# A change to a kernel

A Trainium2 kernel in raw Bass. Each change is traced through the code before it is run; then its result is given, and at the end why.

## The inputs

From the reference program:

~~~python
kernel_name = 'mk_lm_tower_d1_tok_ids768_r4_ff0b1b'
~~~

The reference program's inputs, by name, type and shape:

~~~text
x: int32 [8, 256]
L0_tok_emb: float32 [8000, 192]
L0_tok_Wq: float32 [192, 768]
L0_tok_bq: float32 [768]
L0_tok_Wk: float32 [192, 768]
L0_tok_bk: float32 [768]
L0_tok_Wv: float32 [192, 768]
L0_tok_bv: float32 [768]
L0_tok_Wo: float32 [768, 192]
L0_tok_bo: float32 [192]
L0_tok_W1: float32 [192, 768]
L0_tok_b1: float32 [768]
L0_tok_W2: float32 [768, 192]
L0_tok_b2: float32 [192]
L0_tok_ln1_w: float32 [256, 192]
L0_tok_ln1_b: float32 [256, 192]
L0_tok_ln2_w: float32 [256, 192]
L0_tok_ln2_b: float32 [256, 192]
L0_attn_qkv_w: float32 [576, 192]
L0_attn_qkv_b: float32 [576]
L0_attn_proj_w: float32 [192, 192]
L0_attn_proj_b: float32 [192]
L0_attn_q_norm_w: float32 [16]
L0_attn_k_norm_w: float32 [16]
L0_ffn_gamma_in: float32 [192]
L0_ffn_slots1: float32 [8, 16, 192]
L0_ffn_gamma2: float32 [8, 192]
L0_ffn_w_slot2: float32 [8, 192, 768]
L0_ffn_w1: float32 [8, 4, 192, 1024]
L0_ffn_b1: float32 [8, 4, 1024]
L0_ffn_w2: float32 [8, 4, 512, 192]
L0_ffn_b2: float32 [8, 4, 192]
~~~

## The kernel

This version passes the check below. Parts that the changes do not touch are left out, as marked.

~~~python
from contextlib import ExitStack
import numpy as np
import concourse.bass as bass
from concourse import mybir
ALU = mybir.AluOpType
ACT = mybir.ActivationFunctionType
AX = mybir.AxisListType
F32 = mybir.dt.float32
BF16 = mybir.dt.bfloat16
U32 = mybir.dt.uint32
P = 128
BATCH, SEQ, DIM = 8, 256, 192
HALF = DIM // 2
AUG = HALF + 1
TILES = BATCH * SEQ // P
TPS = SEQ // P
TOK_HID = 768
HC = TOK_HID // P
HEADS, HDIM = 12, 16
QUADS, QH = 3, 4
PARTS = 6
KS = PARTS * HDIM
KM = KS + 2 * QH
SUM = HDIM
GROUP = 64
GPS = SEQ // GROUP
NGROUPS = BATCH * GPS
E1, S1, E2 = 8, 16, 4
MEAN = 4
HID = 512
REST = DIM - P
BUFS = 8
EARLY = 4
ROWS = 4
W = 2
WIDE = 4
STEPS = BATCH // W
ROOT = float(DIM) ** 0.5
# ... lines 39 to 43 left out
ds = bass.ds
# ... lines 45 to 50 left out
class Shared:
    def __init__(self):
        self.t = {}
        self.own, self.before = [], []
# ... lines 55 to 57 left out
        self.before, self.before_scope = self.own, self.own_scope
        self.own, self.own_scope = [], ExitStack()
    def stage_semaphore(self, semaphore):
        s = self.own_scope.enter_context(semaphore)
# ... lines 62 to 66 left out
def fold_weights(nc, g):
    g.next_stage()
    with ExitStack() as ctx:
        sb = lambda name, shape, dt=F32: ctx.enter_context(nc.sbuf_tensor(name, shape, dt))
        sem = lambda name: g.stage_semaphore(nc.semaphore(name))
# ... lines 72 to 74 left out
        w1_t = sb("w1_t", [P, HC, DIM + 1])
        wo = sb("wo", [P, HC, DIM])
        w2 = sb("w2", [P, HC, DIM])
# ... lines 78 to 83 stand in the diff
        slots_rn = sb("slots_rn", [P, 1])
        loaded_qk = sem("loaded_qk")
        loaded_v = sem("loaded_v")
# ... lines 87 to 89 left out
        zeroed = sem("zeroed")
# ... lines 91 to 95 left out
        slots_normed = sem("slots_normed")
# ... lines 97 to 113 left out
        def _(pool):
            pool.dma_start(g.ids[:, :], g.d["ids"]).then_inc(g.ids_loaded, 16)
            nc.gpsimd.memset(g.ident[:, :], 0.0).then_inc(ident_zeroed, 1)
            nc.gpsimd.memset(g.average[:, :], 1.0 / MEAN).then_inc(masks_zeroed, 1)
# ... lines 118 to 141 left out
        def _(act):
# ... lines 143 to 145 left out
            act.dma_start(slots_raw[:, :], g.d["slots1"]).then_inc(loaded_slots, 16)
            nc.scalar.preload_act_table_set(EXP_LN)
            act.wait_ge(loaded_slots, 16)
            nc.scalar.activation(slots_sq[:, :], slots_raw[:, :], ACT.Square,
                                 accum_out=slots_ss[:, :]).then_inc(slots_squared, 1)
# ... lines 151 to 155 left out
            nc.scalar.activation(slots_rn[:, :], slots_ln[:, :], ACT.Exp, scale=-0.5).then_inc(slots_rooted, 1)
        @block.tensor
        def _(pe):
# ... lines 159 to 163 left out
                last.then_inc(folded, 1)
            pe.wait_ge(zeroed, 1)
            pe.wait_ge(row_set, 1)
# ... lines 167 to 177 stand in the diff
                    bank = g.ps[2 + 2 * n + c]
                    for j in range(HC):
                        last = nc.tensor.matmul(bank[0:AUG, 0:DIM], lhs[:, j, c * HALF:c * HALF + AUG],
                                                rhs[:, j, :], start=(j == 0), stop=(c == 0 and j == HC - 1))
                    if c == 1:
                        last = nc.tensor.matmul(bank[0:AUG, 0:DIM], last_row[:, :], tail_bias[:, n, :],
# ... lines 184 to 186 left out
        def _(dve):
# ... lines 188 to 192 left out
            nc.vector.memset(last_row[:, :], 0.0).then_inc(zeroed, 1)
            nc.vector.memset(g.mean_all[:, :], 1.0 / P).then_inc(g.consts_set, 1)
            dve.wait_ge(zeroed, 1)
            nc.vector.memset(last_row[:, HALF:AUG], 1.0).then_inc(row_set, 1)
            for s in range(WIDE):
                nc.vector.memset(g.xt[s][HALF:AUG, :, :], 1.0).then_inc(g.ones_set, 1)
# ... lines 199 to 212 stand in the diff
    with ExitStack() as ctx:
        def sb(name, shape, dt=F32):
            return [ctx.enter_context(nc.sbuf_tensor(f"{name}{s}", shape, dt)) for s in range(WIDE)]
        sem = lambda name: g.stage_semaphore(nc.semaphore(name))
# ... lines 217 to 226 left out
        bn = sb("bn", [P, TPS, 6])
        one = lambda name, shape: ctx.enter_context(nc.sbuf_tensor(name, shape, F32))
# ... lines 229 to 239 left out
        def at(i, s, per=1, n=1):
            return (WIDE * i + s) * per + n
# ... lines 242 to 256 left out
        def _(pool):
            pool.wait_ge(g.operands_loaded, 16 * N_OPERANDS)
            nc.gpsimd.tensor_copy(g.ident_b[:, :], g.ident[:, :])
            nc.gpsimd.tensor_tensor(g.qk_weight[:, :], g.t["qk_weights"][:, 0, :], g.t["qk_weights"][:, 1, :],
                                    ALU.mult).then_inc(tok["weight_made"], 1)
# ... lines 262 to 273 left out
            for r in range(2):
                for s in range(2):
                    rows = g.k_t[s][KS:KM, :, :].rearrange("p (q h) n -> p q h n", h=QH)
# ... lines 277 to 292 left out
            def turn(i, ahead):
                for s in range(WIDE):
                    pe.wait_ge(tok["placed"], at(i, s))
                    if ahead:
                        pe.wait_ge(tok["gelued"], WIDE * (i - 1) + s + 1)
                    for c in range(2):
                        for t in range(TPS):
                            last = nc.tensor.transpose(
                                g.ps[2 * s][0:HALF, c * SEQ + t * P:c * SEQ + (t + 1) * P],
                                placed[s][:, t, c * HALF:(c + 1) * HALF], g.ident[:, :])
                    last.then_inc(tok["turned"], 1)
# ... lines 304 to 381 left out
            def root(i, which):
                n = norms(i, which)
                act.wait_ge(tok["var_ready"], n)
                nc.scalar.activation(log_var[:, :], neg_var[:, :], ACT.Ln, bias=g.eps5[:, :], scale=-1.0
                                     ).then_inc(tok["logged"], 1)
                act.wait_ge(tok["logged"], n)
                nc.scalar.activation(rstd[:, :], log_var[:, :], ACT.Exp, scale=-0.5).then_inc(tok["rooted"], 1)
# ... lines 389 to 508 left out
def attention(nc, g):
    g.next_stage()
    QK = 2 * TPS * HEADS
    with ExitStack() as ctx:
        sb = lambda name, shape, dt=F32: ctx.enter_context(nc.sbuf_tensor(name, shape, dt))
        sem = lambda name: g.stage_semaphore(nc.semaphore("att_" + name))
        q_t, k_t, val, ident_b, weight = g.q_t, g.k_t, g.val, g.ident_b, g.qk_weight
        bn = sb("att_bn", [P, TPS, 6])
        mv = sb("att_mv", [P, TPS, 2])
        log_v = sb("att_log", [P, TPS])
# ... lines 519 to 534 left out
        x_t, mixed_t = g.xt[0:2], g.xt[2]
        S = {n: sem(n) for n in (
            "stats", "mean_var", "logged", "rooted", "normed", "x_turned", "x_kept", "qk_made", "v_made",
            "v_kept", "squared", "summed", "rms_logged", "rms_rooted", "scaled", "weighted", "part1",
            "rem1", "part2", "part3", "q_copied", "k_copied", "filled", "fill_kept_v", "fill_kept_s",
            "max_scored", "maxed", "max_hi", "max_rem", "max_lo", "max_turned", "max_kept",
            "scored", "exped", "mixed", "out_kept", "out_turned", "inverted", "divided", "mixed_turned",
# ... lines 542 to 842 left out
        def _(dve):
# ... lines 844 to 941 left out
            def keep_max(n, s, q):
                count = QUADS * n + q
# ... lines 944 to 957 left out
            def add(n):
# ... lines 959 to 963 left out
            def body(n, s, first=False, stat=True, make=True, fill=True):
# ... lines 965 to 1001 left out
        def _(pool):
            def weigh(n):
                for t in range(TPS):
                    pool.wait_ge(S["scaled"], 2 * n + t + 1)
                    q_part = qk[:, 2 * t * HEADS:(2 * t + 1) * HEADS, :]
                    nc.gpsimd.tensor_tensor(q_part, q_part,
                                            weight[:, :].unsqueeze(1).broadcast_to((P, HEADS, HDIM)), ALU.mult
                                            ).then_inc(S["weighted"], 1)
# ... lines 1010 to 1012 left out
            def body(n, s, first=False, stat=True, make=True, fill=True):
                if make:
                    weigh(n + 2)
            schedule(pool, prologue, body, lambda n, s: None)
# ... lines 1017 to 1267 stand in the diff
                load_slot2(sp, g, 0, s)
            for n in range(EARLY):
                load_expert(sp, g, n)
# ... lines 1271 to 1279 stand in the diff
def load_expert(sp, g, n):
    b = n % BUFS
    sp.dma_start(g.w1[b][:, :], g.d["w1"][n // E2, n % E2]).then_inc(g.w1_loaded[b], 16)
    sp.dma_start(g.w2[b][:, :, :], g.d["w2e"][n // E2, n % E2]).then_inc(g.w2_loaded[b], 16)
def second_slots(nc, g):
    g.next_stage()
    with ExitStack() as ctx:
        def sb(name, shape, dt=F32):
            return [ctx.enter_context(nc.sbuf_tensor(f"ss_{name}{s}", shape, dt)) for s in range(W)]
        sem = lambda name: g.stage_semaphore(nc.semaphore("ss_" + name))
        mean_k = sb("mean_k", [HALF, 2, P])
        square = sb("square", [P, DIM])
        ss = sb("ss", [P, E2])
        log_s = sb("log_s", [P, E2])
        factor = sb("factor", [P, E2])
        se = sb("se", [P, E2, DIM])
        weight, loaded = g.w_slot2, g.w_slot2_loaded
        S = {n: [sem(f"{n}{s}") for s in range(W)] for n in (
            "means", "made", "squared", "logged", "rooted", "normed", "turned", "kept_v", "kept_s")}
# ... lines 1299 to 1321 left out
        def _(pe):
# ... lines 1323 to 1332 left out
            def turn(i, s):
                pe.wait_ge(S["normed"][s], i + 1)
                pe.wait_ge(S["kept_v"][s], i)
                pe.wait_ge(S["kept_s"][s], i)
                for c in range(2):
                    for e in range(E2):
                        last = nc.tensor.transpose(g.ps[4 * s + 2 + c][0:HALF, e * P:(e + 1) * P],
                                                   se[s][:, e, c * HALF:(c + 1) * HALF], g.ident[:, :])
                last.then_inc(S["turned"][s], 1)
# ... lines 1342 to 1348 left out
        def _(act):
            def root(i, s):
                act.wait_ge(S["made"][s], i + 1)
                for e in range(E2):
                    act.wait_ge(S["squared"][s], E2 * i + e)
                    nc.scalar.activation(square[s][:, :],
                                         g.ps[4 * s + e // 2][:, (e % 2) * DIM:(e % 2 + 1) * DIM], ACT.Square,
                                         accum_out=ss[s][:, e:e + 1]).then_inc(S["squared"][s], 1)
                act.wait_ge(S["squared"][s], E2 * (i + 1))
                nc.scalar.activation(log_s[s][:, :], ss[s][:, :], ACT.Ln, scale=1.0 / DIM,
                                     bias=g.eps_dim[:, :]).then_inc(S["logged"][s], 1)
                act.wait_ge(S["logged"][s], i + 1)
                nc.scalar.activation(factor[s][:, :], log_s[s][:, :], ACT.Exp, scale=-0.5
                                     ).then_inc(S["rooted"][s], 1)
            def keep(i, s):
                act.wait_ge(S["turned"][s], i + 1)
                nc.scalar.nop(nofuse=True)
                nc.scalar.copy(dest(i, s, 1), source(s, 1)).then_inc(S["kept_s"][s], 1)
# ... lines 1367 to 1376 left out
            def keep(i, s):
                dve.wait_ge(S["turned"][s], i + 1)
                nc.vector.nop(nofuse=True)
                nc.vector.tensor_copy(dest(i, s, 0), source(s, 0)).then_inc(S["kept_v"][s], 1)
# ... lines 1381 to 1390 left out
        def sb(name, shape, dt=F32):
            return [ctx.enter_context(nc.sbuf_tensor(f"sd_{name}{s}", shape, dt)) for s in range(W)]
        sem = lambda name: g.stage_semaphore(nc.semaphore("sd_" + name))
        yn = sb("yn", [P, GPS, DIM])
        yn_t = [w[:, :, 0:GPS * P] for w in g.w_slot2]
        logits = sb("logits", [P, GPS, P])
# ... lines 1397 to 1402 left out
        comb = sb("comb", [P, GPS, P])
        disp_t = sb("disp_t", [P, GPS, P])
        disp = sb("disp", [P, GPS, P])
        S = {n: sem(n) for n in (
            "yn_turned", "yn_kept_s", "yn_kept_v", "logits_made", "masked", "row_maxed",
            "row_exped", "row_inverted", "combined", "logits_turned", "col_maxed", "col_exped",
            "col_inverted", "dispatched", "disp_turned", "disp_kept", "weights_made", "weights_kept",
            "inputs_kept_s", "inputs_kept_v")}
        fetched = [sem(f"fetched{s}") for s in range(W)]
        inputs_made = [sem(f"inputs_made{s}") for s in range(W)]
        at = lambda i, s, per=1: (W * i + s + 1) * per
# ... lines 1414 to 1568 left out
        def sb(name, shape, dt=F32):
            return [ctx.enter_context(nc.sbuf_tensor(f"ex_{name}{u}", shape, dt)) for u in range(2)]
# ... lines 1571 to 1573 left out
        rows = [ctx.enter_context(nc.sbuf_tensor(f"ex_rows{u}", [P, DIM], F32)) for u in range(ROWS)]
        g.w1 += [ctx.enter_context(nc.sbuf_tensor(f"w1_{b}", [P, 3 * HID], F32)) for b in range(EARLY, BUFS)]
        g.w2 += [ctx.enter_context(nc.sbuf_tensor(f"w2_{b}", [P, HID // P, DIM], F32)) for b in range(EARLY, BUFS)]
        S = {n: sem(n) for n in ("hidden", "gelued", "acted", "made", "kept")}
# ... lines 1578 to 1653 left out
            def keep(n):
                dve.wait_ge(S["made"], n + 1)
                if n >= ROWS:
                    dve.wait_ge(written[n % ROWS], 16 * (n // ROWS))
                nc.vector.tensor_copy(rows[n % ROWS][:, :], out_bank(n)[:, 0:DIM]).then_inc(S["kept"], 1)
# ... lines 1659 to 1667 left out
def combine(nc, g):
    g.next_stage()
    with ExitStack() as ctx:
        def sb(name, shape, dt=F32):
            return [ctx.enter_context(nc.sbuf_tensor(f"co_{name}{s}", shape, dt)) for s in range(WIDE)]
        sem = lambda name: g.stage_semaphore(nc.semaphore("co_" + name))
        rows = sb("rows", [P, GPS, DIM])
        mix = sb("mix", [P, SEQ])
        final = sb("final", [P, TPS, DIM])
        S = {n: sem(n) for n in ("biased_even", "biased_odd", "fetched", "added")}
        mixed = [sem(f"mixed{s}") for s in range(WIDE)]
        stored = [sem(f"stored{s}") for s in range(WIDE)]
        at = lambda i, s: WIDE * i + s + 1
# ... lines 1681 to 1725 left out
        def _(sp):
            g.clear_before(sp)
            with sp.Fori(0, BATCH // WIDE) as i:
                for s in range(WIDE):
                    sp.wait_ge(S["added"], at(i, s))
                    sp.dma_start(g.out[:, ds((WIDE * i + s) * TPS, TPS), :], final[s][:, :, :]
                                 ).then_inc(stored[s], 16)
            for s in range(WIDE):
                sp.wait_ge(stored[s], 16 * BATCH // WIDE)
def tower(nc, d, out):
    g = Shared()
    g.d, g.out = d, out
    with ExitStack() as ctx:
        sb = lambda name, shape, dt=F32: ctx.enter_context(nc.sbuf_tensor(name, shape, dt))
        sem = lambda name: ctx.enter_context(nc.semaphore(name))
        g.psum = ctx.enter_context(nc.psum_tensor("banks", [P, 8, 512], F32))
        g.ps = [g.psum[:, n, :] for n in range(8)]
        g.h = sb("h", [P, TILES, DIM])
        g.ident = sb("ident", [P, P])
        g.average = sb("average", [P, P // MEAN])
# ... lines 1746 to 1752 stand in the diff
        g.w2_loaded = [sem(f"w2_loaded{b}") for b in range(BUFS)]
        g.scratch = nc.dram_tensor("rows_scratch", (E1, E2, P, DIM), F32, kind="Internal").ap()
        g.ids_loaded, g.gathered, g.operands_loaded = sem("ids_loaded"), sem("gathered"), sem("operands_loaded")
        g.ident_made, g.masks_made, g.consts_set = sem("ident_made"), sem("masks_made"), sem("consts_set")
        g.folds_ready, g.ones_set = sem("folds_ready"), sem("ones_set")
        def operands(scope, names):
            for n in names:
                g.t[n] = scope.enter_context(nc.sbuf_tensor(n + "_sb", list(d[n].shape), F32))[
# ... lines 1761 to 1781 left out
        g.yn = sb("yn_all", [P, NGROUPS, DIM])
        g.w_slot2 = [sb(f"w_slot2_{s}", [HALF, 2, E2 * DIM]) for s in range(W)]
        g.w_slot2_loaded = [sem(f"w_slot2_loaded{s}") for s in range(W)]
        g.comb_t = sb("comb_t", [P, BATCH * SEQ])
        g.means_t = sb("means_t", [HALF, 2, E1, NGROUPS, MEAN])
# ... lines 1787 to 1845 left out
~~~

## The check

Each version is built for the chip and then run in the instruction-level simulator with its race detector on. The run must end, and the outputs must be finite and agree with the reference within bounds. A version can fail by a data race, a semaphore race, a deadlock, NaN or inf, wrong values, a read of memory that it has not written, or a refusal by the build. The simulator fills memory that was never written with NaN and refuses most reads of bytes that still belong to an earlier tile.

## Change 1, to the kernel above

~~~diff
--- before.py
+++ after.py
@@ -78,6 +78,7 @@
         tail_bias = sb("tail_bias", [1, 2, DIM])
         last_row = sb("last_row", [1, AUG])
         slots_raw = sb("slots_raw", [P, DIM])
+        slots_two = sb("slots_two", [P, 2 * DIM])
         slots_sq = sb("slots_sq", [P, DIM])
         slots_ss = sb("slots_ss", [P, 1])
         slots_ln = sb("slots_ln", [P, 1])
@@ -167,11 +168,11 @@
             pe.wait_ge(loaded_bias, 16)
             for n, (lhs, rhs, loaded) in enumerate(((wv_t, wo, loaded_v), (w1_t, w2, loaded_1))):
                 if n == 1:
-                    pe.wait_ge(slots_normed, 1)
+                    pe.wait_ge(slots_normed, 2)
                     pe.wait_ge(g.ident_made, 1)
-                    for c in range(2):
-                        last = nc.tensor.transpose(g.ps[6][0:HALF, c * P:(c + 1) * P],
-                                                   slots_raw[:, c * HALF:(c + 1) * HALF], g.ident[:, :])
+                    for c in range(3):
+                        last = nc.tensor.transpose(g.ps[6][:, c * P:(c + 1) * P],
+                                                   slots_two[:, c * P:(c + 1) * P], g.ident[:, :])
                     last.then_inc(slots_turned, 1)
                 pe.wait_ge(loaded, 32)
                 for c in range(2):
@@ -199,14 +200,15 @@
             for n, fold in enumerate((g.qk_fold, g.vo_fold, g.mlp_fold)):
                 if n == 1:
                     dve.wait_ge(slots_rooted, 1)
-                    nc.vector.tensor_scalar(slots_raw[:, :], slots_raw[:, :], slots_rn[:, :], ROOT, ALU.mult,
-                                            ALU.mult).then_inc(slots_normed, 1)
+                    for c in range(2):
+                        nc.vector.tensor_scalar(slots_two[:, c * DIM:(c + 1) * DIM], slots_raw[:, :], slots_rn[:, :],
+                                                ROOT, ALU.mult, ALU.mult).then_inc(slots_normed, 1)
                 for c in range(2):
                     dve.wait_ge(folded, 2 * n + c + 1)
                     nc.vector.tensor_copy(fold[:, c, :], g.ps[2 * n + c][0:AUG, 0:fold.shape[2]]
                                           ).then_inc(g.folds_ready, 1)
             dve.wait_ge(slots_turned, 1)
-            nc.vector.tensor_copy(g.phi_t[:, :, :], g.ps[6][0:HALF, 0:2 * P].rearrange("p (c n) -> p c n", c=2)
+            nc.vector.tensor_copy(g.phi_t[:, :, :], g.ps[6][:, 0:3 * P].rearrange("p (c n) -> p c n", c=3)
                                   ).then_inc(g.folds_ready, 1)
 def token_mixer(nc, g):
     g.next_stage()
@@ -1017,251 +1019,271 @@
 def first_slots(nc, g):
     g.next_stage()
     with ExitStack() as ctx:
-        def sb(name, shape, dt=F32):
-            return [ctx.enter_context(nc.sbuf_tensor(f"fs_{name}{s}", shape, dt)) for s in range(WIDE)]
+        def sb(name, shape, count):
+            return [ctx.enter_context(nc.sbuf_tensor(f"fs_{name}{s}", shape, F32)) for s in range(count)]
         sem = lambda name: g.stage_semaphore(nc.semaphore("fs_" + name))
-        bn = sb("bn", [P, TPS, 6])
         one = lambda name, shape: ctx.enter_context(nc.sbuf_tensor("fs_" + name, shape, F32))
-        mv = one("mv", [P, WIDE * TPS, 2])
-        log_v = one("log_v", [P, WIDE * TPS])
-        factor = one("factor", [P, WIDE * TPS])
-        centred = sb("centred", [P, TPS, DIM])
-        x = sb("x", [P, TPS, DIM])
-        x_t = sb("x_t", [HALF, 2, SEQ])
-        neg_slot = sb("neg_slot", [P, GPS])
-        neg_tok = sb("neg_tok", [P, TPS])
-        disp_t = sb("disp_t", [P, SEQ])
-        disp_sum = sb("disp_sum", [P, GPS])
-        comb = sb("comb", [P, TPS, P])
-        comb_sum = sb("comb_sum", [P, TPS])
-        comb_inv = sb("comb_inv", [P, TPS])
-        disp = sb("disp", [P, GPS, P])
-        square = sb("square", [P, DIM])
-        slot_ss = sb("slot_ss", [P, GPS])
-        eps_part = sb("eps_part", [P, GPS])
-        slot_var = sb("slot_var", [P, GPS])
-        slot_log = sb("slot_log", [P, GPS])
-        slot_fac = sb("slot_fac", [P, GPS])
-        yn = sb("yn", [P, GPS, DIM])
-        mean_rows = sb("mean_rows", [P, DIM])
+        NX, NC = 4, 3
+        bn = one("bn", [P, BATCH, TPS, 6])
+        mv = one("mv", [P, BATCH * TPS, 2])
+        log_v = one("log_v", [P, BATCH * TPS])
+        factor = one("factor", [P, BATCH * TPS])
+        centred = sb("centred", [P, TPS, DIM], 2)
+        x = sb("x", [P, TPS * (DIM + 1)], NX)
+        x_t = sb("x_t", [P, 3, P], 2)
+        neg_slot = one("neg_slot", [P, BATCH, TPS, 2])
+        neg_tok = one("neg_tok", [P, BATCH, TPS])
+        disp_t = sb("disp_t", [P, SEQ], 2)
+        comb = sb("comb", [P, TPS, P], NC)
+        comb_sum = one("comb_sum", [P, BATCH, TPS])
+        comb_inv = one("comb_inv", [P, BATCH, TPS])
+        disp = sb("disp", [P, TPS, P], 2)
+        square = one("square", [P, GPS, DIM])
+        slot_sum = one("slot_sum", [P, BATCH, GPS])
+        slot_ss = one("slot_ss", [P, BATCH, GPS])
+        eps_part = one("eps_part", [P, BATCH, GPS])
+        slot_var = one("slot_var", [P, BATCH, GPS])
+        slot_log = one("slot_log", [P, BATCH, GPS])
+        slot_fac = one("slot_fac", [P, BATCH, GPS])
+        mean_rows = sb("mean_rows", [P, DIM], 2)
         S = {n: sem(n) for n in (
-            "stats", "mean_var", "logged", "rooted", "centred", "weighted", "turned", "kept", "logits",
+            "ones_set", "stats", "mean_var", "logged", "rooted", "centred", "weighted", "turned", "kept", "logits",
             "slot_maxed", "tok_maxed", "disp_exped", "comb_exped", "inverted", "combined", "disp_turned",
-            "comb_turned", "disp_kept", "comb_kept", "slots_made", "squared", "eps_made", "var_made",
-            "slot_logged", "slot_rooted", "slots_normed", "stored", "means_made", "mean_rows_kept",
-            "means_turned", "means_kept", "zeroed")}
-        at = lambda i, s, per=1: (WIDE * i + s + 1) * per
+            "comb_turned", "disp_kept", "comb_kept", "slots_made", "squared", "sums_kept", "eps_made", "var_made",
+            "slot_logged", "slot_rooted", "slots_normed", "means_made", "mean_rows_kept",
+            "means_turned", "means_kept")}
+        MEANS, LOGITS, TURN = 0, (1, 2), 3
+        SLOTS = lambda n: (4 + 2 * (n % 2), 5 + 2 * (n % 2))
+        FEATS = lambda t: slice(1 + t * DIM, 1 + (t + 1) * DIM)
+        AND_ONE = lambda t: slice(t * (DIM + 1), (t + 1) * (DIM + 1))
+        def slots_of(n, gr):
+            t = gr // 2
+            first = t * (DIM + 1) + 1 - t
+            return g.ps[SLOTS(n)[gr % 2]][:, first:first + DIM]
+        def chunks(t):
+            return ((slice(0, P), 2 * t), (slice(0, REST) if t == 0 else slice(REST, P), 1))
         block = ctx.enter_context(nc.Block())
         @block.tensor
         def _(pe):
-            pe.wait_ge(S["zeroed"], 2 * WIDE)
-            with pe.Fori(0, BATCH // WIDE) as i:
-                for s in range(WIDE):
-                    pe.wait_ge(S["weighted"], at(i, s))
-                    for c in range(2):
+            def turn(n):
+                pe.wait_ge(S["weighted"], n + 1)
+                if n >= 2:
+                    pe.wait_ge(S["disp_kept"], n - 1)
+                for c in range(3):
+                    last = nc.tensor.transpose(g.ps[TURN][:, c * P:(c + 1) * P],
+                                               x[n % NX][:, 1 + c * P:1 + (c + 1) * P], g.ident[:, :])
+                last.then_inc(S["turned"], 1)
+            def logits(n):
+                pe.wait_ge(S["kept"], n + 1)
+                pe.wait_ge(S["disp_exped"], GPS * n)
+                pe.wait_ge(S["comb_exped"], TPS * n)
+                for part in range(2):
+                    for to_slots in (True, False):
                         for t in range(TPS):
-                            last = nc.tensor.transpose(
-                                g.ps[2 * s][0:HALF, c * SEQ + t * P:c * SEQ + (t + 1) * P],
-                                x[s][:, t, c * HALF:(c + 1) * HALF], g.ident[:, :])
-                    last.then_inc(S["turned"], 1)
-                for s in range(WIDE):
-                    pe.wait_ge(S["kept"], at(i, s))
-                    bank = g.ps[2 * s + 1]
-                    for c in range(2):
-                        nc.tensor.matmul(bank[:, 0:SEQ], g.phi_t[:, c, :], x_t[s][0:HALF, c, :],
-                                         start=(c == 0), stop=(c == 1))
-                    for t in range(TPS):
-                        for c in range(2):
-                            last = nc.tensor.matmul(bank[:, SEQ + t * P:SEQ + (t + 1) * P],
-                                                    x_t[s][0:HALF, c, t * P:(t + 1) * P], g.phi_t[:, c, :],
-                                                    start=(c == 0), stop=(c == 1))
-                    last.then_inc(S["logits"], 1)
-                for s in range(WIDE):
-                    pe.wait_ge(S["disp_exped"], at(i, s, GPS))
-                    for t in range(TPS):
-                        last = nc.tensor.transpose(g.ps[2 * s][:, t * P:(t + 1) * P],
-                                                   disp_t[s][:, t * P:(t + 1) * P], g.ident[:, :])
-                    last.then_inc(S["disp_turned"], 1)
-                for s in range(WIDE):
-                    pe.wait_ge(S["combined"], at(i, s))
-                    for t in range(TPS):
-                        last = nc.tensor.transpose(g.ps[2 * s + 1][:, t * P:(t + 1) * P], comb[s][:, t, :],
-                                                   g.ident[:, :])
-                    last.then_inc(S["comb_turned"], 1)
-                for s in range(WIDE):
-                    pe.wait_ge(S["disp_kept"], at(i, s, 2))
-                    pe.wait_ge(S["comb_kept"], at(i, s))
-                    for gr in range(GPS):
-                        t = gr // 2
-                        last = nc.tensor.matmul(g.ps[2 * s + gr % 2][:, t * DIM:(t + 1) * DIM],
-                                                disp[s][:, gr, :], x[s][:, t, :], start=True, stop=True)
-                    last.then_inc(S["slots_made"], 1)
-                for s in range(WIDE):
-                    pe.wait_ge(S["slots_normed"], at(i, s, GPS))
-                    for gr in range(GPS):
-                        m0 = gr * (P // MEAN)
-                        last = nc.tensor.matmul(g.ps[2 * s + 1][m0:m0 + P // MEAN, 0:DIM], g.average[:, :],
-                                                yn[s][:, gr, :], start=True, stop=True)
-                    last.then_inc(S["means_made"], 1)
-                for s in range(WIDE):
-                    pe.wait_ge(S["mean_rows_kept"], at(i, s))
-                    for c in range(2):
-                        last = nc.tensor.transpose(g.ps[2 * s][0:HALF, c * P:(c + 1) * P],
-                                                   mean_rows[s][:, c * HALF:(c + 1) * HALF], g.ident[:, :])
-                    last.then_inc(S["means_turned"], 1)
+                            rows, c = chunks(t)[part]
+                            of_x, of_phi = x_t[n % 2][rows, c, :], g.phi_t[rows, c, :]
+                            lhs, rhs = (of_phi, of_x) if to_slots else (of_x, of_phi)
+                            first = 0 if to_slots else P
+                            last = nc.tensor.matmul(g.ps[LOGITS[t]][:, first:first + P], lhs, rhs,
+                                                    start=(part == 0 and to_slots), stop=(part == 1),
+                                                    skip_group_check=True)
+                last.then_inc(S["logits"], 1)
+            def turn_comb(n):
+                pe.wait_ge(S["combined"], n + 1)
+                pe.wait_ge(S["kept"], min(n + 3, BATCH))
+                for t in range(TPS):
+                    last = nc.tensor.transpose(g.ps[TURN][:, t * P:(t + 1) * P], comb[n % NC][:, t, :], g.ident[:, :])
+                last.then_inc(S["comb_turned"], 1)
+            def turn_disp(n):
+                pe.wait_ge(S["disp_exped"], GPS * (n + 1))
+                pe.wait_ge(S["kept"], min(n + 2, BATCH))
+                pe.wait_ge(S["comb_kept"], n)
+                for t in range(TPS):
+                    last = nc.tensor.transpose(g.ps[TURN][:, t * P:(t + 1) * P],
+                                               disp_t[n % 2][:, t * P:(t + 1) * P], g.ident[:, :])
+                last.then_inc(S["disp_turned"], 1)
+            def make_slots(n):
+                pe.wait_ge(S["disp_kept"], n + 1)
+                pe.wait_ge(S["slots_normed"], GPS * (n - 1) if n else 0)
+                for t in range(TPS):
+                    for half in range(2):
+                        rows = slice(GROUP * half, GROUP * (half + 1))
+                        last = nc.tensor.matmul(g.ps[SLOTS(n)[half]][:, AND_ONE(t)], disp[n % 2][rows, t, :],
+                                                x[n % NX][rows, AND_ONE(t)], start=True, stop=True)
+                last.then_inc(S["slots_made"], 1)
+            def make_means(n):
+                pe.wait_ge(S["slots_normed"], GPS * (n + 1))
+                pe.wait_ge(S["means_kept"], 2 * n)
+                for gr in range(GPS):
+                    m0 = gr * (P // MEAN)
+                    last = nc.tensor.matmul(g.ps[MEANS][m0:m0 + P // MEAN, 0:DIM], g.average[:, :],
+                                            g.yn[:, n * GPS + gr, :], start=True, stop=True)
+                last.then_inc(S["means_made"], 1)
+            def turn_means(n):
+                pe.wait_ge(S["mean_rows_kept"], n + 1)
+                for c in range(2):
+                    last = nc.tensor.transpose(g.ps[MEANS][0:HALF, 2 * P + c * P:2 * P + (c + 1) * P],
+                                               mean_rows[n % 2][:, c * HALF:(c + 1) * HALF], g.ident[:, :])
+                last.then_inc(S["means_turned"], 1)
+            pe.wait_ge(S["ones_set"], 2 * NX)
+            turn(0)
+            for n in range(BATCH + 4):
+                if n < BATCH:
+                    logits(n)
+                if 0 <= n - 2 < BATCH:
+                    turn_comb(n - 2)
+                if 0 <= n - 3 < BATCH:
+                    turn_means(n - 3)
+                if 0 <= n - 1 < BATCH:
+                    turn_disp(n - 1)
+                if n + 1 < BATCH:
+                    turn(n + 1)
+                if 0 <= n - 1 < BATCH:
+                    make_slots(n - 1)
+                if 0 <= n - 2 < BATCH:
+                    make_means(n - 2)
         @block.scalar
         def _(act):
             act.wait_ge(g.consts_set, 2)
-            def root(i):
-                act.wait_ge(S["mean_var"], at(i, WIDE - 1, TPS))
-                nc.scalar.activation(log_v[:, :], mv[:, :, 1], ACT.Ln, scale=1.0 + 1e-6 / DIM,
+            def root(pair):
+                cols = slice(2 * pair * TPS, 2 * (pair + 1) * TPS)
+                act.wait_ge(S["mean_var"], 2 * (pair + 1) * TPS)
+                nc.scalar.activation(log_v[:, cols], mv[:, cols, 1], ACT.Ln, scale=1.0 + 1e-6 / DIM,
                                      bias=g.eps_norms[:, :]).then_inc(S["logged"], 1)
-                act.wait_ge(S["logged"], i + 1)
-                nc.scalar.activation(factor[:, :], log_v[:, :], ACT.Exp, scale=-0.5).then_inc(S["rooted"], 1)
-            def body(i, more):
-                for s in range(WIDE):
-                    act.wait_ge(S["turned"], at(i, s))
-                    nc.scalar.copy(x_t[s][0:HALF, :, :], g.ps[2 * s][0:HALF, :].rearrange("p (c n) -> p c n", c=2)
-                                   ).then_inc(S["kept"], 1)
-                for s in range(WIDE):
-                    act.wait_ge(S["slot_maxed"], at(i, s))
-                    act.wait_ge(S["tok_maxed"], at(i, s))
-                    for gr in range(GPS):
-                        cols = slice(gr * GROUP, (gr + 1) * GROUP)
-                        nc.scalar.activation(disp_t[s][:, cols], g.ps[2 * s + 1][:, cols], ACT.Exp,
-                                             bias=neg_slot[s][:, gr:gr + 1], accum_out=disp_sum[s][:, gr:gr + 1]
-                                             ).then_inc(S["disp_exped"], 1)
-                    for t in range(TPS):
-                        nc.scalar.activation(comb[s][:, t, :], g.ps[2 * s + 1][:, SEQ + t * P:SEQ + (t + 1) * P],
-                                             ACT.Exp, bias=neg_tok[s][:, t:t + 1],
-                                             accum_out=comb_sum[s][:, t:t + 1]).then_inc(S["comb_exped"], 1)
-                if more:
-                    root(i + 1)
-                for s in range(WIDE):
-                    act.wait_ge(S["disp_turned"], at(i, s))
-                    for half in range(2):
-                        rows = slice(GROUP * half, GROUP * (half + 1))
-                        nc.scalar.copy(disp[s][rows, half::2, :],
-                                       g.ps[2 * s][rows, 0:SEQ].rearrange("p (t n) -> p t n", t=TPS)
-                                       ).then_inc(S["disp_kept"], 1)
-                def root_slots(s):
-                    act.wait_ge(S["var_made"], at(i, s))
-                    nc.scalar.activation(slot_log[s][:, :], slot_var[s][:, :], ACT.Ln, scale=1.0 / DIM
-                                         ).then_inc(S["slot_logged"], 1)
-                    act.wait_ge(S["slot_logged"], at(i, s))
-                    nc.scalar.activation(slot_fac[s][:, :], slot_log[s][:, :], ACT.Exp, scale=-0.5
-                                         ).then_inc(S["slot_rooted"], 1)
-                for s in range(WIDE):
-                    act.wait_ge(S["slots_made"], at(i, s))
-                    for gr in range(GPS):
-                        t = gr // 2
-                        act.wait_ge(S["squared"], at(i, s, GPS) - GPS + gr)
-                        nc.scalar.activation(square[s][:, :],
-                                             g.ps[2 * s + gr % 2][:, t * DIM:(t + 1) * DIM], ACT.Square,
-                                             accum_out=slot_ss[s][:, gr:gr + 1]).then_inc(S["squared"], 1)
-                    if s:
-                        root_slots(s - 1)
-                root_slots(WIDE - 1)
-                for s in range(WIDE):
-                    act.wait_ge(S["means_made"], at(i, s))
-                    nc.scalar.copy(mean_rows[s][:, :], g.ps[2 * s + 1][:, 0:DIM]).then_inc(S["mean_rows_kept"], 1)
-                for s in range(WIDE):
-                    nc.scalar.nop(nofuse=True)
-                    nc.scalar.copy(g.yn[:, ds((WIDE * i + s) * GPS, GPS), :], yn[s][:, :, :]
-                                   ).then_inc(S["stored"], 1)
+                act.wait_ge(S["logged"], pair + 1)
+                nc.scalar.activation(factor[:, cols], log_v[:, cols], ACT.Exp, scale=-0.5).then_inc(S["rooted"], 1)
+            def keep(n):
+                act.wait_ge(S["turned"], n + 1)
+                if n >= 2:
+                    act.wait_ge(S["logits"], n - 1)
+                nc.scalar.copy(x_t[n % 2][:, :, :], g.ps[TURN][:, 0:3 * P].rearrange("p (c n) -> p c n", c=3)
+                               ).then_inc(S["kept"], 1)
+            def disp_exp(n):
+                act.wait_ge(S["slot_maxed"], n + 1)
+                if n >= 2:
+                    act.wait_ge(S["disp_turned"], n - 1)
+                for gr in range(GPS):
+                    t, half = gr // 2, gr % 2
+                    nc.scalar.activation(disp_t[n % 2][:, gr * GROUP:(gr + 1) * GROUP],
+                                         g.ps[LOGITS[t]][:, half * GROUP:(half + 1) * GROUP], ACT.Exp,
+                                         bias=neg_slot[:, n, t, half:half + 1]).then_inc(S["disp_exped"], 1)
+            def comb_exp(n):
+                act.wait_ge(S["tok_maxed"], n + 1)
+                if n >= NC:
+                    act.wait_ge(S["comb_turned"], n - NC + 1)
+                for t in range(TPS):
+                    nc.scalar.activation(comb[n % NC][:, t, :], g.ps[LOGITS[t]][:, P:2 * P], ACT.Exp,
+                                         bias=neg_tok[:, n, t:t + 1], accum_out=comb_sum[:, n, t:t + 1]
+                                         ).then_inc(S["comb_exped"], 1)
+            def squares(n):
+                act.wait_ge(S["slots_made"], n + 1)
+                act.wait_ge(S["squared"], GPS * n)
+                for gr in range(GPS):
+                    nc.scalar.activation(square[:, gr, :], slots_of(n, gr), ACT.Square,
+                                         accum_out=slot_ss[:, n, gr:gr + 1]).then_inc(S["squared"], 1)
+            def root_slots(n):
+                act.wait_ge(S["var_made"], n + 1)
+                nc.scalar.activation(slot_log[:, n, :], slot_var[:, n, :], ACT.Ln, scale=1.0 / DIM
+                                     ).then_inc(S["slot_logged"], 1)
+                act.wait_ge(S["slot_logged"], n + 1)
+                nc.scalar.activation(slot_fac[:, n, :], slot_log[:, n, :], ACT.Exp, scale=-0.5
+                                     ).then_inc(S["slot_rooted"], 1)
+            def keep_mean_rows(n):
+                act.wait_ge(S["means_made"], n + 1)
+                if n >= 2:
+                    act.wait_ge(S["means_turned"], n - 1)
+                nc.scalar.copy(mean_rows[n % 2][:, :], g.ps[MEANS][:, 0:DIM]).then_inc(S["mean_rows_kept"], 1)
             root(0)
-            with act.Fori(0, BATCH // WIDE - 1) as i:
-                body(i, more=True)
-            body(BATCH // WIDE - 1, more=False)
+            keep(0)
+            root(1)
+            for n in range(BATCH + 4):
+                if 0 <= n - 3 < BATCH:
+                    keep_mean_rows(n - 3)
+                if 0 <= n - 2 < BATCH:
+                    squares(n - 2)
+                    root_slots(n - 2)
+                if n < BATCH:
+                    disp_exp(n)
+                if n + 1 < BATCH:
+                    keep(n + 1)
+                if n < BATCH:
+                    comb_exp(n)
+                if n in (1, 3):
+                    root(2 + n // 2)
         @block.vector
         def _(dve):
-            def row_stats(i):
-                dve.wait_ge(S["rooted"], i)
-                for s in range(WIDE):
-                    for t in range(TPS):
-                        nc.vector.nop(nofuse=True)
-                        row = g.h[:, ds(TPS * (WIDE * i + s) + t, 1), :].rearrange("p a n -> p (a n)")
-                        nc.vector.bn_stats(bn[s][:, t, :], row).then_inc(S["stats"], 1)
-                dve.wait_ge(S["centred"], WIDE * TPS * i)
-                for s in range(WIDE):
-                    dve.wait_ge(S["stats"], at(i, s, TPS))
-                    nc.vector.nop(nofuse=True)
-                    for t in range(TPS):
-                        nc.vector.bn_aggr(mv[:, s * TPS + t, :], bn[s][:, t, :]).then_inc(S["mean_var"], 1)
-            def centre(i):
-                dve.wait_ge(S["rooted"], i + 1)
-                dve.wait_ge(S["weighted"], WIDE * i)
-                for s in range(WIDE):
-                    for t in range(TPS):
-                        row = g.h[:, ds(TPS * (WIDE * i + s) + t, 1), :].rearrange("p a n -> p (a n)")
-                        col = s * TPS + t
-                        nc.vector.tensor_scalar(centred[s][:, t, :], row, mv[:, col, 0:1], factor[:, col:col + 1],
-                                                ALU.subtract, ALU.mult).then_inc(S["centred"], 1)
-            def body(i, more):
-                dve.wait_ge(S["slots_made"], WIDE * i)
-                dve.wait_ge(S["centred"], at(i, WIDE - 1, TPS))
-                for s in range(WIDE):
-                    nc.vector.tensor_tensor(x[s][:, :, :], centred[s][:, :, :],
-                                            g.t["gamma_in"].unsqueeze(1).broadcast_to((P, TPS, DIM)), ALU.mult
-                                            ).then_inc(S["weighted"], 1)
-                for s in range(WIDE):
-                    dve.wait_ge(S["logits"], at(i, s))
-                    nc.vector.tensor_reduce(neg_slot[s][:, :],
-                                            g.ps[2 * s + 1][:, 0:SEQ].rearrange("p (g n) -> p g n", g=GPS),
-                                            AX.X, ALU.max, negate=True).then_inc(S["slot_maxed"], 1)
-                    nc.vector.tensor_reduce(neg_tok[s][:, :],
-                                            g.ps[2 * s + 1][:, SEQ:].rearrange("p (t n) -> p t n", t=TPS),
-                                            AX.X, ALU.max, negate=True).then_inc(S["tok_maxed"], 1)
-                if more:
-                    row_stats(i + 1)
-                for s in range(WIDE):
-                    dve.wait_ge(S["comb_exped"], at(i, s, TPS))
-                    nc.vector.reciprocal(comb_inv[s][:, :], comb_sum[s][:, :]).then_inc(S["inverted"], 1)
-                    dve.wait_ge(S["inverted"], at(i, s))
-                    nc.vector.tensor_tensor(comb[s][:, :, :], comb[s][:, :, :],
-                                            comb_inv[s][:, :].unsqueeze(2).broadcast_to((P, TPS, P)), ALU.mult
-                                            ).then_inc(S["combined"], 1)
-                for s in range(WIDE):
-                    dve.wait_ge(S["comb_turned"], at(i, s))
-                    nc.vector.nop(nofuse=True)
-                    nc.vector.tensor_copy(g.comb_t[:, ds((WIDE * i + s) * SEQ, SEQ)], g.ps[2 * s + 1][:, 0:SEQ]
-                                          ).then_inc(S["comb_kept"], 1)
-                if more:
-                    centre(i + 1)
-                def norm_slots(s):
-                    dve.wait_ge(S["slot_rooted"], at(i, s))
-                    for gr in range(GPS):
-                        t = gr // 2
-                        nc.vector.scalar_tensor_tensor(
-                            out=yn[s][:, gr, :], in0=g.ps[2 * s + gr % 2][:, t * DIM:(t + 1) * DIM],
-                            scalar=slot_fac[s][:, gr:gr + 1], in1=g.t["gamma2"], op0=ALU.mult, op1=ALU.mult
-                            ).then_inc(S["slots_normed"], 1)
-                dve.wait_ge(S["stored"], WIDE * i)
-                for s in range(WIDE):
-                    nc.vector.scalar_tensor_tensor(out=eps_part[s][:, :], in0=disp_sum[s][:, :], scalar=1e-6,
-                                                   in1=disp_sum[s][:, :], op0=ALU.mult, op1=ALU.mult
-                                                   ).then_inc(S["eps_made"], 1)
-                for s in range(WIDE):
-                    dve.wait_ge(S["eps_made"], at(i, s))
-                    dve.wait_ge(S["squared"], at(i, s, GPS))
-                    nc.vector.tensor_tensor(slot_var[s][:, :], slot_ss[s][:, :], eps_part[s][:, :], ALU.add
-                                            ).then_inc(S["var_made"], 1)
-                    if s:
-                        norm_slots(s - 1)
-                norm_slots(WIDE - 1)
-                for s in range(WIDE):
-                    dve.wait_ge(S["means_turned"], at(i, s))
-                    nc.vector.nop(nofuse=True)
-                    for c in range(2):
-                        nc.vector.tensor_copy(
-                            g.means_t[:, c, :, ds((WIDE * i + s) * GPS, GPS), :],
-                            g.ps[2 * s][0:HALF, c * P:(c + 1) * P].rearrange("p (g k m) -> p k g m", g=GPS, k=E1)
-                            ).then_inc(S["means_kept"], 1)
-            row_stats(0)
-            centre(0)
-            with dve.Fori(0, BATCH // WIDE - 1) as i:
-                body(i, more=True)
-            body(BATCH // WIDE - 1, more=False)
+            def row_stats(n):
+                for t in range(TPS):
+                    nc.vector.bn_stats(bn[:, n, t, :], g.h[:, TPS * n + t, :]).then_inc(S["stats"], 1)
+                dve.wait_ge(S["stats"], TPS * (n + 1))
+                for t in range(TPS):
+                    nc.vector.bn_aggr(mv[:, n * TPS + t, :], bn[:, n, t, :]).then_inc(S["mean_var"], 1)
+            def maxima(n):
+                dve.wait_ge(S["logits"], n + 1)
+                both = g.psum[:, LOGITS[0]:LOGITS[1] + 1, :]
+                nc.vector.tensor_reduce(neg_slot[:, n, :, :], both[:, :, 0:P].rearrange("p t (h n) -> p t h n", h=2),
+                                        AX.X, ALU.max, negate=True).then_inc(S["slot_maxed"], 1)
+                nc.vector.tensor_reduce(neg_tok[:, n, :], both[:, :, P:2 * P],
+                                        AX.X, ALU.max, negate=True).then_inc(S["tok_maxed"], 1)
+            def invert(n):
+                dve.wait_ge(S["comb_exped"], TPS * (n + 1))
+                nc.vector.reciprocal(comb_inv[:, n, :], comb_sum[:, n, :]).then_inc(S["inverted"], 1)
+            def keep_comb(n):
+                dve.wait_ge(S["comb_turned"], n + 1)
+                nc.vector.tensor_copy(g.comb_t[:, n * SEQ:(n + 1) * SEQ], g.ps[TURN][:, 0:SEQ]
+                                      ).then_inc(S["comb_kept"], 1)
+            def keep_disp(n):
+                dve.wait_ge(S["disp_turned"], n + 1)
+                if n >= 2:
+                    dve.wait_ge(S["slots_made"], n - 1)
+                nc.vector.tensor_copy(disp[n % 2][:, :, :], g.ps[TURN][:, 0:SEQ].rearrange("p (t n) -> p t n", t=TPS)
+                                      ).then_inc(S["disp_kept"], 1)
+            def slot_variance(n):
+                dve.wait_ge(S["slots_made"], n + 1)
+                for t in range(TPS):
+                    col = 0 if t == 0 else 2 * (DIM + 1) - 1
+                    a = SLOTS(n)[0]
+                    nc.vector.tensor_copy(slot_sum[:, n, 2 * t:2 * t + 2], g.psum[:, a:a + 2, col]
+                                          ).then_inc(S["sums_kept"], 1)
+                dve.wait_ge(S["sums_kept"], 2 * (n + 1))
+                nc.vector.scalar_tensor_tensor(out=eps_part[:, n, :], in0=slot_sum[:, n, :], scalar=1e-6,
+                                               in1=slot_sum[:, n, :], op0=ALU.mult, op1=ALU.mult
+                                               ).then_inc(S["eps_made"], 1)
+                dve.wait_ge(S["eps_made"], n + 1)
+                dve.wait_ge(S["squared"], GPS * (n + 1))
+                nc.vector.tensor_tensor(slot_var[:, n, :], slot_ss[:, n, :], eps_part[:, n, :], ALU.add
+                                        ).then_inc(S["var_made"], 1)
+            def norm_slots(n):
+                dve.wait_ge(S["slot_rooted"], n + 1)
+                for gr in range(GPS):
+                    nc.vector.scalar_tensor_tensor(
+                        out=g.yn[:, n * GPS + gr, :], in0=slots_of(n, gr), scalar=slot_fac[:, n, gr:gr + 1],
+                        in1=g.t["gamma2"], op0=ALU.mult, op1=ALU.mult).then_inc(S["slots_normed"], 1)
+            def keep_means(n):
+                dve.wait_ge(S["means_turned"], n + 1)
+                for c in range(2):
+                    nc.vector.tensor_copy(
+                        g.means_t[:, c, :, n * GPS:(n + 1) * GPS, :],
+                        g.ps[MEANS][0:HALF, 2 * P + c * P:2 * P + (c + 1) * P].rearrange(
+                            "p (g k m) -> p k g m", g=GPS, k=E1)).then_inc(S["means_kept"], 1)
+            for n in range(4):
+                row_stats(n)
+            for n in range(BATCH + 4):
+                if n < BATCH:
+                    maxima(n)
+                if 0 <= n - 2 < BATCH:
+                    slot_variance(n - 2)
+                    keep_comb(n - 2)
+                if 0 <= n - 1 < BATCH:
+                    keep_disp(n - 1)
+                if 0 <= n - 2 < BATCH:
+                    norm_slots(n - 2)
+                if 0 <= n - 3 < BATCH:
+                    keep_means(n - 3)
+                if n + 4 < BATCH:
+                    row_stats(n + 4)
+                if n < BATCH:
+                    invert(n)
         @block.sync
         def _(sp):
             for s in range(W):
@@ -1271,9 +1293,36 @@
             g.clear_before(sp)
         @block.gpsimd
         def _(pool):
-            for s in range(WIDE):
-                nc.gpsimd.memset(disp[s][0:GROUP, 1::2, :], 0.0).then_inc(S["zeroed"], 1)
-                nc.gpsimd.memset(disp[s][GROUP:P, 0::2, :], 0.0).then_inc(S["zeroed"], 1)
+            def make_x(n):
+                pool.wait_ge(S["rooted"], n // 2 + 1)
+                if n >= 2:
+                    pool.wait_ge(S["weighted"], n - 1)
+                for t in range(TPS):
+                    col = n * TPS + t
+                    nc.gpsimd.tensor_scalar(centred[n % 2][:, t, :], g.h[:, col, :], mv[:, col, 0:1],
+                                            factor[:, col:col + 1], ALU.subtract, ALU.mult
+                                            ).then_inc(S["centred"], 1)
+                pool.wait_ge(S["centred"], TPS * (n + 1))
+                if n >= NX:
+                    pool.wait_ge(S["slots_made"], n - NX + 1)
+                nc.gpsimd.tensor_tensor(x[n % NX][:, 1:1 + TPS * DIM].rearrange("p (t d) -> p t d", t=TPS),
+                                        centred[n % 2][:, :, :],
+                                        g.t["gamma_in"].unsqueeze(1).broadcast_to((P, TPS, DIM)), ALU.mult
+                                        ).then_inc(S["weighted"], 1)
+            def scale_comb(n):
+                pool.wait_ge(S["inverted"], n + 1)
+                nc.gpsimd.tensor_tensor(comb[n % NC][:, :, :], comb[n % NC][:, :, :],
+                                        comb_inv[:, n, :].unsqueeze(2).broadcast_to((P, TPS, P)), ALU.mult
+                                        ).then_inc(S["combined"], 1)
+            for s in range(NX):
+                for col in (0, TPS * (DIM + 1) - 1):
+                    nc.gpsimd.memset(x[s][:, col:col + 1], 1.0).then_inc(S["ones_set"], 1)
+            for n in range(3):
+                make_x(n)
+            for n in range(BATCH):
+                scale_comb(n)
+                if n + 3 < BATCH:
+                    make_x(n + 3)
 def load_slot2(sp, g, i, s):
     sp.dma_start(g.w_slot2[s][:, :, :], g.d["w_slot2"][ds(W * i + s, 1)].rearrange("a p c n -> (a p) c n")
                  ).then_inc(g.w_slot2_loaded[s], 16)
@@ -1746,7 +1795,7 @@
         g.block_mask = sb("block_mask", [P, P])
         g.eps5, g.eps6, g.rms_eps, g.eps_norms, g.eps_dim = (
             sb(name, [P, 1]) for name in ("eps5", "eps6", "rms_eps", "eps_norms", "eps_dim"))
-        g.phi_t = sb("phi_t", [HALF, 2, P])
+        g.phi_t = sb("phi_t", [P, 3, P])
         g.w1 = [sb(f"w1_{b}", [P, 3 * HID]) for b in range(EARLY)]
         g.w2 = [sb(f"w2_{b}", [P, HID // P, DIM]) for b in range(EARLY)]
         g.w1_loaded = [sem(f"w1_loaded{b}") for b in range(BUFS)]
~~~

### Trace

1. Hunks in order.
   - `slots_two [P, 384]` is added in `fold_weights`.
   - The PE waits `slots_normed` 2 and makes three 128-wide transposes into bank 6.
   - DVE fills both halves of `slots_two` and copies 3×128 columns to `phi_t`.
   - `first_slots` is rewritten. It has static trips over 8 sequences and rings `x` 4, `comb` 3, and `x_t`, `disp_t`, `disp`, `centred`, `mean_rows` 2. Bank 0 holds means, 1 and 2 logits, 3 turns, 4 to 7 slots.
   - Centring, gamma and comb scaling move to Pool, which also sets ones columns in place of the zero memsets.
   - `phi_t` becomes `[P, 3, P]`.

2. `slots_two` and `phi_t`. Two `tensor_scalar` writes cover 0:192 and 192:384, each with one increment, and the PE waits 2. Chunk 0 holds features 0..127. Chunk 1 holds 128..191 on rows 0..63 and 0..63 on rows 64..127. Chunk 2 holds 64..191. The fold banks for n=0,1 are 2..5, so bank 6 is free, and 384 fp32 fit in it. `slots_turned` orders the copy.

3. Does `x_t` use the same split? `x` columns 1..384 hold both tiles' features. `chunks(0)` gives chunk 0 whole and chunk 1 rows 0:64. `chunks(1)` gives chunk 2 whole and chunk 1 rows 64:128. These are features 0..127 plus 128..191, and 64..191 plus 0..63. Both operands take the same rows, so every feature counts once.

4. Logit groups sharing a bank. Only `part == 0 and to_slots` has start. For bank 1 the order is: start on 0:128, then no start on 128:256, then accumulation on both. The Trainium skill's PSUM page says that a start clears the whole bank's bits and a later flagless write overwrites where they are clear. That is the page's first idiom, with disjoint columns. The start precedes the token half, so no partial sum is lost.

5. Row tiles. Part 1 writes bank 1 from rows 0:64 and bank 2 from rows 64:128. `make_slots` uses `SLOTS(n)[half]`, so row half 0 writes 4 or 6 and half 1 writes 5 or 7. Different row halves never share a bank in either step.

6. Columns of the slots. `AND_ONE(0)` is 0:193 with the one at 0. `AND_ONE(1)` is 193:386 with the one at 385. `slots_of` starts at 1 and at 193. The sum columns are 0 and `2 * 193 - 1 = 385`. The ones memsets hit 0 and 385, giving 4×2 = 8 increments against a wait of `2 * NX` = 8. `make_x` writes 1:385 only, so the ones survive. The `slot_sum` index 2t+half equals `gr`. The sum of `disp` over 64 tokens replaces the old accumulator output.

7. Removed zeros. Old `disp` needed zero halves because it contracted all rows. The new matmul contracts 64 rows, so the memsets have no role. `keep_disp` writes all of `[P, 2, P]` before `make_slots` reads it.

8. Bank 3 overwrites. PE order in trip n: `turn_comb(n-2)`, `turn_disp(n-1)`, `turn(n+1)`.
   - Trip 0: `turn(1)` follows `logits(0)`, which waited kept 1.
   - Trip 2: `turn_comb(0)` waits kept 3, so `turn(2)` is drained. `turn_disp(1)` waits comb_kept 1. `turn(3)` waits disp_kept 2.
   - Trip 7 has no turn after `turn_disp(6)`. Does `turn_comb(6)` in trip 8 overwrite an unread result? `make_slots(6)` in between waits disp_kept 7. Trip 9 is covered by `make_slots(7)` with disp_kept 8.

9. Rings.
   - `x`: `make_x(4)` waits slots_made 1, the last reader of slot 0.
   - `comb`: `comb_exp(3)` waits comb_turned 1.
   - `disp_t`: `disp_exp(2)` waits disp_turned 1.
   - `disp`: `keep_disp(2)` waits slots_made 1.
   - `x_t`: `keep(2)` waits logits 1.
   - `centred`: `make_x(2)` waits weighted 1.
   - `mean_rows(2)` waits means_turned 1.
   - `square`: `squares(n)` waits squared 4n.

10. PE writes against readers in the other banks. `logits(n)` waits disp_exped 4n and comb_exped 2n, and these follow slot_maxed and tok_maxed. `make_slots(n)` waits slots_normed 4(n-1), so batch n-2 in the same pair is fully read, sums included. `make_means(n)` waits means_kept 2n, and `turn_means` waits mean_rows_kept n+1. Columns 256:512 stay in bank 0.

11. ACT and DVE reads at once. `disp_exp(n)` waits only slot_maxed, while DVE may still run the token maximum on banks 1 and 2. `squares(n)` and the `slot_sum` copies both start on slots_made. The skill's PSUM page counts read with read on one bank and quadrant as a collision. No printed line orders these. Nothing is written by either, so a detector of conflicting accesses finds no writer. Whether the simulator polices pure reads is not shown. This stays a live risk.

12. Deadlock, trip n=3.
    - `logits(3)` needs kept 4 from ACT trip 2.
    - `turn_comb(1)` needs Pool's scale of 1, after DVE's `invert(1)` in trip 1.
    - `turn_means(0)` needs the first ACT step of trip 3.
    - `turn_disp(2)` needs comb_kept 2, which DVE gives after `turn_comb(1)`.
    - `turn(4)` needs disp_kept 3 and weighted 5.
    - `make_x(4)` needs rooted 3, from `root(2)` in ACT trip 1, whose mean_var 12 comes from `row_stats(5)` in DVE trip 1.
    - `keep(4)` follows `turn(4)`, and `invert(3)` comes after `comb_exp(3)`.

    The first trip is alike: `make_x(2)` needs `root(1)`, which follows only `keep(0)`. In trip 10 `keep_mean_rows(7)`, `turn_means(7)` and `keep_means(7)` chain forward. No cycle appears.

13. Legality and values. Pool touches only SBUF. The two-bank read `g.psum[:, a:a+2, col]` takes its partitions from dim 0. The reductions keep [2,2] and [2]. `scale_comb` waits inverted, itself after both exponentials. `g.yn` and `g.comb_t` indices equal the old ones with n for `WIDE*i+s`. `first_slots` shrinks, from about 56 KB per partition to about 27 KB. `phi_t` adds 512 bytes for every stage, and the total for the tightest stage cannot be formed.

14. Weighing. The ring and bank waits all close, and the feature split and ones columns agree. The riskiest new writing access is `turn_comb(6)` over bank 3 without a turn before it, closed by `pe.wait_ge(S["disp_kept"], n + 1)` in `make_slots`. What remains is the unordered ACT and DVE reads of one bank (a conflict only if pure reads are checked) and the 512 resident bytes. The forecast is a pass.

Verdict before the run: it passes the check (chance of passing: 79 in 100).

### Result

The version failed with a data race.

~~~text
PsumBankConflict: PSUM bank conflict (core 0): Activation READ(banks) and the earlier DVE READ(banks) both use PSUM bank 1, partitions 0-31, and nothing orders them: the earlier instruction is DVE instruction #551 and engine Activation is only synchronized with DVE instructions through #550.
Prior Instruction I-4213 : DVE TensorReduce out=[dt.float32@fs_neg_tok_set:[[16, 128], [1, 2]]] in=[dt.float32@banks_set+640:[[4096, 128], [512, 2], [1, 128]]] op=AluOpType.max axis=AxisListType.X negate=True  update:S[fs_tok_maxed]++1
Current Instruction I-3985 : ACT Activation wait:S[fs_slot_maxed]>=1 out=[dt.float32@fs_disp_t0_set:[[256, 128], [1, 64]]] in=[dt.float32@banks_set+512:[[4096, 128], [1, 64]], dt.float32@fs_neg_slot_set:[[32, 128], [1, 1]], 1, 0] func=ActivationFunctionType.Exp  update:S[fs_disp_exped]++1
~~~

## Trying a fix

Step 11 found this fault: `disp_exp(0)`, ACT I-3985, reads bank 1 after `fs_slot_maxed` alone, while DVE I-4213, instruction #551, still reads it for `fs_neg_tok`. ACT needs `tok_maxed` first. The step's second pair, `squares` and the sum copies, needs the `squared` wait ahead of those copies.

~~~diff
--- before.py
+++ after.py
@@ -1161,4 +1161,5 @@
             def disp_exp(n):
                 act.wait_ge(S["slot_maxed"], n + 1)
+                act.wait_ge(S["tok_maxed"], n + 1)
                 if n >= 2:
                     act.wait_ge(S["disp_turned"], n - 1)
@@ -1241,4 +1242,5 @@
             def slot_variance(n):
                 dve.wait_ge(S["slots_made"], n + 1)
+                dve.wait_ge(S["squared"], GPS * (n + 1))
                 for t in range(TPS):
                     col = 0 if t == 0 else 2 * (DIM + 1) - 1
@@ -1251,5 +1253,4 @@
                                                ).then_inc(S["eps_made"], 1)
                 dve.wait_ge(S["eps_made"], n + 1)
-                dve.wait_ge(S["squared"], GPS * (n + 1))
                 nc.vector.tensor_tensor(slot_var[:, n, :], slot_ss[:, n, :], eps_part[:, n, :], ALU.add
                                         ).then_inc(S["var_made"], 1)
~~~

Both maxima now finish before either exponential reads banks 1 and 2, and all four squares finish before DVE copies the sums. `maxima(n)` waits for nothing from `disp_exp(n)`, and `squares(n)` waits for nothing from `slot_variance(n)`, so neither order closes a cycle. Banks 0 and 3 already hand over through PE waits. No space is added. The remaining risk is a fault in left-out lines or a value error that the first stop hid. Chance of passing: 88 in 100.

The patched version passed the check.

The run confirms that the patched version passes the simulator's check; it was not run on a chip. The patch cures the fault by ordering the reads themselves. It gives up the overlap of the first Exp with the token maximum, and of the squares with the sum copies. The `tok_maxed` wait left in `comb_exp` is now redundant. The `squared` hunk was not tested alone, so the run does not prove it necessary. The printed code shows no other place to mend.

## Why change 1 failed

The deciding rule is on the PSUM page of the Trainium skill: two engines may not access one bank and quadrant at once, reads against reads and disjoint columns included. The page reports ScalarE-read with VectorE-read raising `PSUM_COLLISION`, mostly with wrong data, so a chip could be harmed too (this kernel was not run on one). Before the change, ACT waited for both `slot_maxed` and `tok_maxed` ahead of its first Exp, and the dispatch sums came from the Exp's accumulator output, so DVE had no sum column to read from PSUM.

The trace in hindsight. Step 11 found both overlaps and cited the read-against-read rule, then set it aside: "Nothing is written by either, so a detector of conflicting accesses finds no writer." That assumed the detector looks for a writer, although nothing in the stated check says so and the cited page needs none. The removed lines gave a warning as well: the old loop took both maxima's waits together, and the new `disp_exp` dropped the second. Step 14 kept the matter as a condition and forecast a pass, against its own cited rule.

The second pair, `squares(n)` against the `slot_sum` copies, was real by that same rule. No message reports it, and the patched version does not have it.

Step 13's "about 27 KB" is high: the new `first_slots` buffers add to 25,824 bytes per partition. Nothing rested on it. Steps 3, 6, 8 and 9, on the feature split, the ones columns, the bank 3 order and the rings, recount as written.

To carry over. When a change splits, moves or drops waits between ScalarE and VectorE readers of PSUM, or gives one of them a new read, check that every read of a bank and quadrant by one engine is ordered with the other's, even where both only read and their columns are disjoint.
